# A change to a kernel

A Trainium2 kernel in Tile for eight cores. Each change is traced through the code before it is run; then its result is given, and at the end why.

## The inputs

From the reference program:

~~~python
kernel_name = 'mk_xattn_ffn_d1_seqx_r4_282c24'
~~~

The reference program's inputs, by name, type and shape, before any split over the cores:

~~~text
x: bfloat16 [32, 256, 256]
ctx_1024: bfloat16 [32, 120, 256]
L0_xattn_Wq: bfloat16 [256, 256]
L0_xattn_Wk: bfloat16 [256, 256]
L0_xattn_Wv: bfloat16 [256, 256]
L0_xattn_Wp: bfloat16 [256, 256]
L0_xattn_bp: bfloat16 [256]
L0_ffn_norm_weight: bfloat16 [256]
L0_ffn_router_weight: bfloat16 [16, 256]
L0_ffn_router_bias: bfloat16 [16]
L0_ffn_fc1_weight: bfloat16 [16, 1024, 256]
L0_ffn_fc1_bias: bfloat16 [16, 1024]
L0_ffn_fc2_weight: bfloat16 [16, 256, 1024]
L0_ffn_fc2_bias: bfloat16 [16, 256]
~~~

## The kernel

This version passes the check below. Parts that the changes do not touch are left out, as marked.

~~~python
# ... lines 1 to 4 stand in the diff
BF = mybir.dt.bfloat16
F32 = mybir.dt.float32
F16 = mybir.dt.float16
I32 = mybir.dt.int32
U32 = mybir.dt.uint32
CORES = ("core_a", "core_b", "hbm")
GROUP = [list(range(8))]
# ... lines 12 to 19 stand in the diff
        "ctx_1024": (CORES, None, None),
        "L0_ffn_fc1_weight": (CORES, None, None),
        "L0_ffn_fc1_bias": (CORES, None),
        "L0_ffn_fc2_weight": (CORES, None, None),
        "L0_ffn_fc2_bias": (CORES, None),
    }
def kernel(tc, ins, outs):
    nc = tc.nc
    V, S, G, T = nc.vector, nc.scalar, nc.gpsimd, nc.tensor
# ... lines 29 to 35 stand in the diff
            return pp.tile(shape, dt, name=name, tag="m", bufs=4)
# ... lines 37 to 59 stand in the diff
        nc.sync.dma_start(out=rb[:], in_=ins["L0_ffn_router_bias"].rearrange("(o d) -> o d", o=1))
        wn = sb.tile([128, 4, 2048], BF, name="wn", tag="wnsel")
        w1n = [wn[:, e].rearrange("p (c d) -> p c d", c=8) for e in range(2)]
        w2n = [wn[:, 2 + e].rearrange("p (c f) -> p c f", c=2) for e in range(2)]
        b1 = sb.tile([128, 2, 8], BF, name="b1")
        b1f = sb.tile([128, 2, 8], F32, name="b1f")
        b2 = sb.tile([1, 2, 256], BF, name="b2")
        for e in range(2):
            nc.sync.dma_start(out=w1n[e], in_=ins["L0_ffn_fc1_weight"][e].rearrange("(p c) d -> p c d", c=8))
# ... lines 69 to 86 stand in the diff
        V.tensor_scalar(out=pm[:, 0:1], in0=pidx[:], scalar1=16, scalar2=None, op0=ALU.bitwise_and)
        V.tensor_scalar(out=pm[:, 1:2], in0=pidx[:], scalar1=0x38, scalar2=7, op0=ALU.bitwise_and, op1=ALU.logical_shift_left)
        V.tensor_scalar(out=pm[:, 2:3], in0=pidx[:], scalar1=7, scalar2=None, op0=ALU.bitwise_and)
        pmf = sb.tile([128, 4], F32, name="pmf")
        V.tensor_copy(pmf[:, 0:3], pm[:, 0:3])
        meo = sb.tile([128, 2], F32, name="meo")
        V.tensor_scalar(out=meo[:, 0:1], in0=pmf[:, 0:1], scalar1=-1.0 / 16, scalar2=1.0, op0=ALU.mult, op1=ALU.add)
        V.tensor_scalar(out=meo[:, 1:2], in0=pmf[:, 0:1], scalar1=1.0 / 16, scalar2=None, op0=ALU.mult)
        ctxT = sb.tile([128, 2, 4, 120], BF, name="ctxT")
        for c in range(2):
            tp = m_ps([128, 4, 120], BF, "ctp")
            for b in range(4):
                T.transpose(tp[:, b, :], ctx[:, b, c * 128:(c + 1) * 128], ident[0:120, 0:120])
            S.copy(ctxT[:, c], tp[:])
        kT = sb.tile([128, 2, 2, 480], BF, name="kT")
        for oc in range(2):
            kp = m_ps([128, 480], F32, "kp")
            for kc in range(2):
                T.matmul(kp[:], lhsT=wk_[:, kc, oc * 128:(oc + 1) * 128], rhs=ctxT[:, kc].rearrange("p b s -> p (b s)"), start=(kc == 0), stop=(kc == 1))
            V.tensor_scalar(out=kT[:, oc, 0], in0=kp[:], scalar1=meo[:, 0:1], scalar2=None, op0=ALU.mult)
            S.activation(out=kT[:, oc, 1], in_=kp[:], func=AF.Copy, scale=meo[:, 1:2])
        wqc = sb.tile([128, 2, 256], BF, name="wqc")
        cm = m_ps([128, 256], F32, "cm")
        for kc in range(2):
            T.matmul(cm[:], lhsT=onesb[:], rhs=wq[:, kc], start=(kc == 0), stop=(kc == 1))
        for kc in range(2):
            V.scalar_tensor_tensor(out=wqc[:, kc], in0=cm[:], scalar=-1.0 / 256, in1=wq[:, kc], op0=ALU.mult, op1=ALU.add)
# ... lines 114 to 126 left out
        G.memset(vz[:, :, :, 16:17], 1.0)
        pb = [None] * 4
        def stage_q(b):
# ... lines 130 to 137 left out
            tp = m_ps([128, 2, 256], BF, "xtp")
# ... lines 139 to 154 left out
        def stage_v(b):
            vp = m_ps([120, 256], F32, "vp")
            for kc in range(2):
                T.matmul(vp[:], lhsT=ctxT[:, kc, b, :], rhs=wv[:, kc], start=(kc == 0), stop=(kc == 1))
            V.tensor_copy(vz[:, b, :, 0:16], vp[:].rearrange("p (h d) -> p h d", d=16))
        smT = sb.tile([128, 2, 18], F32, name="smT")
        wr = sb.tile([128, 2, 16], F32, name="wr")
        wrb = sb.tile([128, 2, 2, 16], BF, name="wrb")
        Rv = sb.tile([128, 16], F32, name="Rv")
# ... lines 164 to 168 left out
        def stage_router():
            tp = m_ps([128, 2, 18], BF, "smtp")
# ... lines 171 to 184 left out
            rp = m_ps([128, 16], F32, "wnorm")
            for c in range(2):
                T.matmul(rp[:], lhsT=onesf[:], rhs=sq[:, c], start=(c == 0), stop=(c == 1))
            rs = sb.tile([128, 16], F32, name="rs")
            V.tensor_scalar(out=rs[:], in0=rp[:], scalar1=16.2 * 16.2, scalar2=1e-12, op0=ALU.mult, op1=ALU.add)
            G.tensor_tensor(out=Rv[:], in0=rs[:], in1=half[:], op=ALU.pow)
            wp_ps = m_ps([128, 2, 256], BF, "wptp")
            for dc in range(2):
                for kc in range(2):
                    T.transpose(wp_ps[:, dc, kc * 128:(kc + 1) * 128], wpx[:, kc, dc * 128:(dc + 1) * 128], ident[:])
            V.tensor_copy(wpT[:], wp_ps[:])
            pw = m_ps([128, 2, 16], F32, "pw")
            for kc in range(2):
                n = 0
                for dc in range(2):
                    for a in range(2):
                        T.matmul(pw[:, kc, :], lhsT=wpT[:, dc, kc * 128:(kc + 1) * 128], rhs=wrb[:, dc, a, :], start=(n == 0), stop=(n == 3))
# ... lines 202 to 204 left out
            split(wpx[:, :, 256:272], wpx[:, :, 272:288], pws[:])
            bpT = sb.tile([128, 2], BF, name="bpT")
            V.tensor_copy(bpT[:], smT[:, :, 17])
            bw = m_ps([1, 16], F32, "bw")
            n = 0
            for dc in range(2):
                for a in range(2):
                    T.matmul(bw[:], lhsT=bpT[:, dc:dc + 1], rhs=wrb[:, dc, a, :], start=(n == 0), stop=(n == 3))
# ... lines 213 to 216 left out
            rbp = m_ps([128, 16], F32, "rbp")
            T.matmul(rbp[:], lhsT=onesb[0:1, :], rhs=rb[:], start=True, stop=True)
            V.tensor_copy(rbb[:], rbp[:])
        rsum = sb.tile([128, 8, 16], F32, name="rsum")
        OT = sb.tile([128, 8, 2, 128], BF, name="OT", tag="otres")
        x1 = sb.tile([128, 8, 256], F32, name="x1")
        st2 = sb.tile([128, 8, 6], F32, name="st2")
        mv2 = sb.tile([128, 8, 2], F32, name="mv2")
        u2 = sb.tile([128, 8], F32, name="u2")
# ... lines 226 to 231 stand in the diff
            for oc in range(2):
                for hf in range(2):
                    sp = s_ps("sp")
                    for par in range(2):
                        for ii in range(2):
                            r0 = 32 * (2 * hf + ii)
                            T.matmul(sp[0:120, ii, par * 256:(par + 1) * 256], lhsT=kT[r0:r0 + 32, oc, par, b * 120:(b + 1) * 120], rhs=qT[r0:r0 + 32, oc, b * 256:(b + 1) * 256], start=True, stop=True)
                    h0 = oc * 8 + hf * 4
                    S.activation(out=P[:, h0:h0 + 4, :], in_=sp[0:120].rearrange("p a (c q) -> p (a c) q", c=2), func=AF.Exp, scale=SCALE)
            pb[b] = P
        def stage_o(b):
            P = pb[b]
            for h2 in range(2):
                t = 2 * b + h2
                op = m_ps([128, 16, 17], F32, "op")
                for h in range(16):
                    T.matmul(op[:, h, :], lhsT=P[:, h, h2 * 128:(h2 + 1) * 128], rhs=vz[:, b, h, :], start=True, stop=True)
                On = wk.tile([128, 16, 16], BF, name="On")
                V.reciprocal(rsum[:, t, :], op[:, :, 16])
                V.tensor_tensor(out=On[:], in0=op[:, :, 0:16], in1=rsum[:, t, :].unsqueeze(2).to_broadcast([128, 16, 16]), op=ALU.mult)
                ot = m_ps([128, 2, 128], BF, "otp")
                for c in range(2):
                    T.transpose(ot[:, c, :], On[:, c * 8:(c + 1) * 8, :].rearrange("p h d -> p (h d)"), ident[:])
                V.tensor_copy(OT[:, t], ot[:])
        def stage_x1(t):
            xp = m_ps([128, 288], F32, "xp")
            T.matmul(xp[:], lhsT=onesb[0:1, :], rhs=bpx[:], start=True, stop=False)
            for c in range(2):
                T.matmul(xp[:], lhsT=xT[:, c, t * 128:(t + 1) * 128], rhs=ix[:, c], start=False, stop=False)
            for c in range(2):
                T.matmul(xp[:], lhsT=OT[:, t, c, :], rhs=wpx[:, c], start=False, stop=(c == 1))
            S.copy(x1[:, t, :], xp[:, 0:256])
            V.bn_stats(out=st2[:, t, :], in_=xp[:, 0:256])
            V.bn_aggr(out=mv2[:, t, :], in_=st2[:, t, :])
            V.tensor_reduce(out=rl[:, t, :], in_=xp[:, 256:288].rearrange("p (a e) -> p e a", a=2), axis=AX.X, op=ALU.add)
            G.tensor_scalar(out=u2[:, t:t + 1], in0=mv2[:, t, 1:2], scalar1=1.0 + EPS, scalar2=EPS * EPS, op0=ALU.mult, op1=ALU.add)
            G.tensor_tensor(out=s2[:, t:t + 1], in0=u2[:, t:t + 1], in1=mhalf[:, t:t + 1], op=ALU.pow)
            V.tensor_scalar(out=lg[:, t, :], in0=rl[:, t, :], scalar1=s2[:, t:t + 1], scalar2=None, op0=ALU.mult)
            V.tensor_scalar(out=rows[:, t, 0:256], in0=x1[:, t, :], scalar1=mv2[:, t, 0:1], scalar2=s2[:, t:t + 1], op0=ALU.subtract, op1=ALU.mult)
# ... lines 271 to 275 left out
        def stage_prob(t0, n):
            ts = slice(t0, t0 + n)
            V.tensor_tensor(out=lb[:, ts], in0=lg[:, ts], in1=rbb[:].unsqueeze(1).to_broadcast([128, n, 16]), op=ALU.add)
            V.tensor_reduce(out=mx[:, ts], in_=lb[:, ts], axis=AX.X, op=ALU.max)
            V.tensor_tensor(out=lb[:, ts], in0=lb[:, ts], in1=mx[:, ts].unsqueeze(2).to_broadcast([128, n, 16]), op=ALU.subtract)
            S.activation(out=pe[:, ts], in_=lb[:, ts], func=AF.Exp)
# ... lines 282 to 414 stand in the diff
                    for dc in range(2):
                        T.transpose(tp[:, dc, :], gt[:, e, g, dc * 128:(dc + 1) * 128], ident[:])
# ... lines 417 to 423 stand in the diff
                    for k in range(2):
                        fc = 2 * f2 + k
# ... lines 426 to 478 stand in the diff
~~~

## The check

Each version is built for the chip and then run in the instruction-level simulator with its race detector on. The run must end, and the outputs must be finite and agree with the reference within bounds. A version can fail by a data race, a semaphore race, a deadlock, NaN or inf, wrong values, a read of memory that it has not written, or a refusal by the build. The simulator fills memory that was never written with NaN and refuses most reads of bytes that still belong to an earlier tile. Tile gives a tile its slot at its first write; tiles of one tag take their slots in the order in which the code first writes them, while other ready work may be reordered; a deadlock over slots is found when the kernel is built.

## Change 1, to the kernel above

~~~diff
--- before.py
+++ after.py
@@ -1,4 +1,6 @@
+import concourse.replica_groups as rgs
 from concourse import mybir, bass
+from concourse.libnrt import PhysicalAddress
 AF = mybir.ActivationFunctionType
 ALU = mybir.AluOpType
 AX = mybir.AxisListType
@@ -12,8 +14,9 @@
 SCALE = 0.25
 EPS = 1e-5
 ROW = 272
-YROW = 264
-NROUNDS = 7
+YROW = 260
+NROUNDS = 6
+FIRST = (0.02, 0.05, 0.075, 0.095, 0.115, 0.14, 0.2)
 def input_shard_spec():
     return {
         "x": (CORES, None, None),
@@ -29,7 +32,7 @@
     out = outs[0]
     pid = V.partition_id()
     zrows = nc.dram_tensor("zrows", [8, 128, 8, ROW], BF)
-    ydr = [nc.dram_tensor(f"ydr{e}", [8, 128, 4, YROW], BF) for e in range(2)]
+    ydr = [nc.dram_tensor(f"ydr{e}", [4097, YROW], BF) for e in range(2)]
     with tc.sbuf_pool(name="sb", bufs=1) as sb, tc.sbuf_pool(name="wk", bufs=2) as wk, \
             tc.psum_pool(name="ps", bufs=1) as pp:
         def m_ps(shape, dt=F32, name="m"):
@@ -37,23 +40,25 @@
         def s_ps(name="s"):
             return pp.tile([128, 2, 512], F32, name=name, tag="s", bufs=2)
         xt = sb.tile([128, 4, 2, 256], BF, name="xt")
-        xin = ins["x"]
-        for b in range(4):
-            nc.sync.dma_start(out=xt[:, b], in_=xin[b].rearrange("(p h) d -> p h d", h=2))
         wq = sb.tile([128, 2, 256], BF, name="wq")
         wk_ = sb.tile([128, 2, 256], BF, name="wk_")
         wv = sb.tile([128, 2, 256], BF, name="wv")
         wpx = sb.tile([128, 2, 288], BF, name="wpx")
         ctx = sb.tile([120, 4, 256], BF, name="ctx")
         small = sb.tile([18, 256], BF, name="small")
+        xin = ins["x"]
+        wsrc = lambda n: ins["L0_xattn_" + n].rearrange("(c k) m -> k c m", c=2)
         nc.scalar.dma_start(out=ctx[:], in_=ins["ctx_1024"].rearrange("b s d -> s b d"))
-        nc.scalar.dma_start(out=wk_[:], in_=ins["L0_xattn_Wk"].rearrange("(c k) m -> k c m", c=2))
-        nc.scalar.dma_start(out=wq[:], in_=ins["L0_xattn_Wq"].rearrange("(c k) m -> k c m", c=2))
-        nc.scalar.dma_start(out=wv[:], in_=ins["L0_xattn_Wv"].rearrange("(c k) m -> k c m", c=2))
-        nc.scalar.dma_start(out=wpx[:, :, 0:256], in_=ins["L0_xattn_Wp"].rearrange("(c k) m -> k c m", c=2))
-        nc.sync.dma_start(out=small[0:16, :], in_=ins["L0_ffn_router_weight"][:, :])
-        nc.sync.dma_start(out=small[16:17, :], in_=ins["L0_ffn_norm_weight"].rearrange("(o d) -> o d", o=1))
-        nc.sync.dma_start(out=small[17:18, :], in_=ins["L0_xattn_bp"].rearrange("(o d) -> o d", o=1))
+        nc.sync.dma_start(out=xt[:, 0], in_=xin[0].rearrange("(p h) d -> p h d", h=2))
+        nc.scalar.dma_start(out=wk_[:], in_=wsrc("Wk"))
+        nc.sync.dma_start(out=wq[:], in_=wsrc("Wq"))
+        for b in range(1, 4):
+            nc.sync.dma_start(out=xt[:, b], in_=xin[b].rearrange("(p h) d -> p h d", h=2))
+        nc.scalar.dma_start(out=wv[:], in_=wsrc("Wv"))
+        nc.scalar.dma_start(out=small[0:16, :], in_=ins["L0_ffn_router_weight"][:, :])
+        nc.scalar.dma_start(out=small[16:17, :], in_=ins["L0_ffn_norm_weight"].rearrange("(o d) -> o d", o=1))
+        nc.scalar.dma_start(out=small[17:18, :], in_=ins["L0_xattn_bp"].rearrange("(o d) -> o d", o=1))
+        nc.sync.dma_start(out=wpx[:, :, 0:256], in_=wsrc("Wp"))
         bpx = sb.tile([1, 288], BF, name="bpx")
         nc.sync.dma_start(out=bpx[:, 0:256], in_=ins["L0_xattn_bp"].rearrange("(o d) -> o d", o=1))
         rb = sb.tile([1, 16], BF, name="rb")
@@ -69,18 +74,18 @@
             nc.sync.dma_start(out=w2n[e], in_=ins["L0_ffn_fc2_weight"][e].rearrange("(c p) f -> p c f", c=2))
         nc.sync.dma_start(out=b1[:], in_=ins["L0_ffn_fc1_bias"].rearrange("e (p c) -> p e c", c=8))
         nc.sync.dma_start(out=b2[:], in_=ins["L0_ffn_fc2_bias"].rearrange("(o e) d -> o e d", o=1))
+        onesb = sb.tile([128, 128], BF, name="onesb")
+        V.memset(onesb[:], 1.0)
         onesf = sb.tile([128, 128], F32, name="onesf")
         V.memset(onesf[:], 1.0)
-        onesb = sb.tile([128, 128], BF, name="onesb")
-        V.memset(onesb[:], 1.0)
+        ident = sb.tile([128, 128], BF, name="ident")
+        G.affine_select(out=ident[:], in_=onesb[:], pattern=[[-1, 128]], compare_op=ALU.is_equal, fill=0.0, base=0, channel_multiplier=1)
         identf = sb.tile([128, 128], F32, name="identf")
         G.affine_select(out=identf[:], in_=onesf[:], pattern=[[-1, 128]], compare_op=ALU.is_equal, fill=0.0, base=0, channel_multiplier=1)
-        ident = sb.tile([128, 128], BF, name="ident")
-        G.tensor_copy(ident[:], identf[:])
         ix = sb.tile([128, 2, 288], BF, name="ix")
         G.memset(ix[:, :, 0:256], 0.0)
         for c in range(2):
-            G.tensor_copy(ix[:, c, c * 128:(c + 1) * 128], identf[:])
+            G.tensor_copy(ix[:, c, c * 128:(c + 1) * 128], ident[:])
         pidx = sb.tile([128, 1], I32, name="pidx")
         G.iota(pidx[:], pattern=[[0, 1]], base=0, channel_multiplier=1)
         pm = sb.tile([128, 4], I32, name="pm")
@@ -226,6 +231,8 @@
         s2 = sb.tile([128, 8], F32, name="s2")
         rl = sb.tile([128, 8, 16], F32, name="rl")
         lg = sb.tile([128, 8, 16], F32, name="lg")
+        lge = sb.tile([128, 16, 8], F32, name="lge")
+        x1r = sb.tile([128, 8, 256], F32, name="x1r")
         rows = sb.tile([128, 8, ROW], BF, name="rows")
         def stage_s(b):
             P = wk.tile([120, 16, 256], BF, name="P", tag="big")
@@ -282,133 +289,263 @@
             V.tensor_reduce(out=sm[:, ts], in_=pe[:, ts], axis=AX.X, op=ALU.add)
             V.reciprocal(rs_[:, ts], sm[:, ts])
             V.tensor_tensor(out=rows[:, ts, 256:272], in0=pe[:, ts], in1=rs_[:, ts].unsqueeze(2).to_broadcast([128, n, 16]), op=ALU.mult)
+        def stage_rot(b):
+            for g in range(4):
+                u0 = 2 * (b ^ g)
+                gsl = slice(32 * g, 32 * g + 32)
+                V.tensor_copy(lge[gsl, :, u0:u0 + 2], lg[gsl, 2 * b:2 * b + 2, :].rearrange("p t e -> p e t"))
         stage_q(0)
+        stage_q(1)
         stage_s(0)
         stage_v(0)
+        stage_q(2)
+        stage_q(3)
+        stage_s(1)
+        stage_o(0)
+        stage_v(1)
         stage_router()
-        for b in range(1, 4):
-            stage_q(b)
-            stage_s(b)
-            stage_v(b)
-            stage_o(b - 1)
-            stage_x1(2 * b - 2)
-            stage_x1(2 * b - 1)
-            if b == 2:
-                stage_prob(0, 4)
+        stage_v(2)
+        stage_v(3)
+        stage_s(2)
+        stage_o(1)
+        stage_x1(0)
+        stage_x1(1)
+        stage_rot(0)
+        stage_s(3)
+        stage_o(2)
+        stage_x1(2)
+        stage_x1(3)
+        stage_rot(1)
         stage_o(3)
+        stage_x1(4)
+        stage_x1(5)
+        stage_rot(2)
         stage_x1(6)
         stage_x1(7)
-        fin = sb.tile([128, 8, 2048], BF, name="fin")
+        stage_rot(3)
+        bd = sb.tile([128, 128], F32, name="bd")
+        V.memset(bd[:], 0.0)
+        V.memset(bd[0:64, 0:64], 1.0)
+        V.memset(bd[64:128, 64:128], 1.0)
+        bdp = sb.tile([128, 128], BF, name="bdp")
+        V.tensor_copy(bdp[:], bd[:])
+        bdn = sb.tile([128, 128], BF, name="bdn")
+        V.tensor_scalar(out=bdn[:], in0=bd[:], scalar1=-1.0, scalar2=None, op0=ALU.mult)
+        tri = sb.tile([128, 128], BF, name="tri")
+        G.affine_select(out=tri[:], in_=bdp[:], pattern=[[1, 128]], compare_op=ALU.is_gt, fill=0.0, base=0, channel_multiplier=-1)
+        Re = sb.tile([128, 1], F32, name="Re")
+        for e in range(2):
+            ps_ = slice(64 * e, 64 * e + 64)
+            V.tensor_copy(Re[ps_], Rv[ps_, bass.ds(pid * 2 + e, 1)])
+        NT = 7
+        NDV = 4
+        k7 = sb.tile([128, NT], F32, name="k7")
+        G.iota(k7[:], pattern=[[1, NT]], base=1, channel_multiplier=0, allow_small_or_imprecise_dtypes=True)
+        ftab = sb.tile([128, NT], F32, name="ftab")
+        for k in range(NT):
+            V.memset(ftab[:, k:k + 1], FIRST[k])
+        dfirst = sb.tile([128, NT], F32, name="dfirst")
+        edges = (-1.0,) + FIRST + (1.0,)
+        for k in range(NT):
+            V.memset(dfirst[:, k:k + 1], edges[k + 1] - edges[k])
+        dwid = sb.tile([128, NT], F32, name="dwid")
+        for k in range(NT):
+            V.memset(dwid[:, k:k + 1], (edges[k + 2] - edges[k + 1]) - (edges[k + 1] - edges[k]))
+        thr = sb.tile([128, NT], F32, name="thr")
+        V.memset(thr[:, 0:NDV], 511.5)
+        V.memset(thr[:, NDV:NT], -7169.0)
+        T1 = sb.tile([128, NT], F32, name="T1")
+        V.tensor_scalar(out=T1[:], in0=ftab[:], scalar1=Re[:], scalar2=None, op0=ALU.mult)
+        sv = sb.tile([128, 4, 128], F16, name="sv")
+        G.iota(sv[:], pattern=[[1, 4], [4, 128]], base=0, channel_multiplier=0, allow_small_or_imprecise_dtypes=True)
+        scol = sb.tile([128, 4], F32, name="scol")
+        G.iota(scol[:], pattern=[[1, 4]], base=0, channel_multiplier=4, allow_small_or_imprecise_dtypes=True)
+        scolh = sb.tile([128, 4], F32, name="scolh")
+        V.tensor_scalar(out=scolh[:], in0=scol[:], scalar1=0.5, scalar2=None, op0=ALU.add)
+        cu = sb.tile([128, 4], F16, name="cu")
+        V.tensor_copy(cu[:, 0:2], pmf[:, 1:3])
+        V.tensor_scalar(out=cu[:, 2:4], in0=pmf[:, 1:3], scalar1=-1.0, scalar2=None, op0=ALU.mult)
+        oneb = sb.tile([16, 16], F32, name="oneb")
+        V.memset(oneb[:], 1.0)
+        bd16 = sb.tile([16, 16], F32, name="bd16")
+        G.affine_select(out=bd16[:], in_=oneb[:], pattern=[[0, 16]], compare_op=ALU.is_ge, fill=0.0, base=-8, channel_multiplier=1)
+        em = sb.tile([16, 2], F32, name="em")
+        V.tensor_copy(em[:, 1:2], bd16[:, 0:1])
+        V.tensor_scalar(out=em[:, 0:1], in0=bd16[:, 0:1], scalar1=-1.0, scalar2=1.0, op0=ALU.mult, op1=ALU.add)
+        tri16 = sb.tile([16, 16], F32, name="tri16")
+        sh16 = sb.tile([16, 16], F32, name="sh16")
+        V.tensor_scalar(out=tri16[:, 0:8], in0=oneb[:, 0:8], scalar1=em[:, 0:1], scalar2=None, op0=ALU.mult)
+        V.tensor_scalar(out=tri16[:, 8:16], in0=oneb[:, 0:8], scalar1=em[:, 1:2], scalar2=None, op0=ALU.mult)
+        G.affine_select(out=tri16[:], in_=tri16[:], pattern=[[1, 16]], compare_op=ALU.is_gt, fill=0.0, base=0, channel_multiplier=-1)
+        G.affine_select(out=sh16[:], in_=tri16[:], pattern=[[-1, 16]], compare_op=ALU.is_equal, fill=0.0, base=1, channel_multiplier=1)
+        V.tensor_tensor(out=sh16[:], in0=identf[0:16, 0:16], in1=sh16[:], op=ALU.subtract)
+        rcol = sb.tile([16, 1], F32, name="rcol")
+        rci = sb.tile([16, 1], I32, name="rci")
+        V.tensor_scalar(out=rci[:], in0=pidx[0:16], scalar1=7, scalar2=9, op0=ALU.bitwise_and, op1=ALU.logical_shift_left)
+        V.tensor_copy(rcol[:], rci[:])
+        iopos = sb.tile([128, 128], BF, name="iopos")
+        G.iota(iopos[:], pattern=[[1, 128]], base=0, channel_multiplier=0, allow_small_or_imprecise_dtypes=True)
+        posc = sb.tile([128, 2], F32, name="posc")
+        G.iota(posc[:, 0:1], pattern=[[0, 1]], base=0, channel_multiplier=1, allow_small_or_imprecise_dtypes=True)
+        V.tensor_scalar(out=posc[:, 1:2], in0=posc[:, 0:1], scalar1=-4096.0, scalar2=None, op0=ALU.add)
+        nullr = sb.tile([1, YROW], BF, name="nullr")
+        V.memset(nullr[:], 0.0)
+        V.memset(nullr[:, 257:258], -1.0)
+        for e in range(2):
+            nc.sync.dma_start(out=ydr[e][4096:4097, :], in_=nullr[:])
+        fin = sb.tile([128, 8, 8, 256], BF, name="fin")
+        G.memset(fin[:], 0.0)
         L = sb.tile([128, 128], F32, name="L")
-        ball = sb.tile([1, 8, 128], F32, name="ball")
-        with tc.collective(replica_groups=GROUP, shared_outs=[L[:], zrows[:], ball[:], ydr[0][:], ydr[1][:], fin[:]], sems=6) as cc:
+        SN = sb.tile([16, 16], F32, name="SN")
+        yv = [ydr[e][0:4096, :].rearrange("(r p g) f -> p r (g f)", r=8, g=4) for e in range(2)]
+        with tc.collective(replica_groups=GROUP, shared_outs=[L[:], zrows[:], SN[:], ydr[0][:], ydr[1][:], fin[:]], sems=9) as cc:
             lgt = m_ps([128, 128], F32, "lgt")
-            lge = sb.tile([128, 16, 8], F32, name="lge")
-            V.tensor_copy(lge[:], lg[:].rearrange("p t e -> p e t"))
             T.transpose(lgt[:], lge[:].rearrange("p e t -> p (e t)"), identf[:])
             lgs = sb.tile([128, 128], F32, name="lgs")
             V.tensor_copy(lgs[:], lgt[:])
             i0 = cc.remote_dma_broadcast_einops(L[:], lgs[:], remote_sem=cc.sems[0], rearrange="R (S e t) f -> S (e R t) f", sizes={"e": 2, "t": 8})
-            stage_prob(4, 4)
+            stage_prob(0, 8)
             zr = zrows[:].rearrange("r p t f -> p r (t f)")
             i1 = cc.remote_dma_broadcast_einops(zr, rows[:].rearrange("p t f -> p (t f)"), remote_sem=cc.sems[1], repeat="R p f -> S p R f")
+            for g in range(4):
+                gsl = slice(32 * g, 32 * g + 32)
+                if g == 0:
+                    nc.sync.dma_start(out=x1r[gsl], in_=x1[gsl])
+                else:
+                    for v in range(4):
+                        w = v ^ g
+                        nc.sync.dma_start(out=x1r[gsl, 2 * v:2 * v + 2], in_=x1[gsl, 2 * w:2 * w + 2])
             cc.wait_inc(cc.sems[0], i0, acquire=[L[:]])
-            bd = sb.tile([128, 128], F32, name="bd")
-            V.memset(bd[:], 0.0)
-            V.memset(bd[0:64, 0:64], 1.0)
-            V.memset(bd[64:128, 64:128], 1.0)
-            tri = sb.tile([128, 128], F32, name="tri")
-            G.affine_select(out=tri[:], in_=bd[:], pattern=[[1, 128]], compare_op=ALU.is_gt, fill=0.0, base=0, channel_multiplier=-1)
-            kv = sb.tile([128, 7], F32, name="kv")
-            G.iota(kv[:], pattern=[[1, 7]], base=1, channel_multiplier=0, allow_small_or_imprecise_dtypes=True)
             lo = sb.tile([128, 1], F32, name="lo")
-            step = sb.tile([128, 1], F32, name="step")
-            for e in range(2):
-                ps_ = slice(64 * e, 64 * e + 64)
-                V.tensor_scalar(out=lo[ps_], in0=Rv[ps_, bass.ds(pid * 2 + e, 1)], scalar1=-1.0, scalar2=None, op0=ALU.mult)
-                V.tensor_scalar(out=step[ps_], in0=Rv[ps_, bass.ds(pid * 2 + e, 1)], scalar1=2.0 / 8, scalar2=None, op0=ALU.mult)
-            Tt = sb.tile([128, 7], F32, name="Tt")
-            cnt = sb.tile([128, 7], F32, name="cnt")
-            junk = sb.tile([128, 128], F32, name="junk")
-            ge = sb.tile([128, 7], F32, name="ge")
-            nge = sb.tile([128, 1], F32, name="nge")
+            V.tensor_scalar(out=lo[:], in0=Re[:], scalar1=-1.0, scalar2=None, op0=ALU.mult)
+            Tt = T1
+            wid = None
             for r in range(NROUNDS):
-                V.tensor_scalar(out=Tt[:], in0=kv[:], scalar1=step[:], scalar2=lo[:], op0=ALU.mult, op1=ALU.add)
-                for k in range(7):
-                    V.tensor_scalar(out=junk[:], in0=L[:], scalar1=Tt[:, k:k + 1], scalar2=0.0, op0=ALU.is_ge, op1=ALU.add, accum_out=cnt[:, k:k + 1])
-                tot = m_ps([128, 7], F32, "tot")
-                T.matmul(tot[:], lhsT=bd[:], rhs=cnt[:], start=True, stop=True)
-                V.tensor_scalar(out=ge[:], in0=tot[:], scalar1=511.5, scalar2=0.0, op0=ALU.is_ge, op1=ALU.add, accum_out=nge[:])
-                V.scalar_tensor_tensor(out=lo[:], in0=nge[:], scalar=step[:], in1=lo[:], op0=ALU.mult, op1=ALU.add)
-                V.tensor_scalar(out=step[:], in0=step[:], scalar1=0.125, scalar2=None, op0=ALU.mult)
+                cnt = wk.tile([128, NT], BF, name="cnt")
+                for k in range(NT):
+                    if k < NDV:
+                        junk = wk.tile([128, 128], BF, name=f"junk{k}")
+                        V.tensor_scalar(out=junk[:], in0=L[:], scalar1=Tt[:, k:k + 1], scalar2=0.0, op0=ALU.is_ge, op1=ALU.add, accum_out=cnt[:, k:k + 1])
+                    else:
+                        junk = wk.tile([128, 128], BF, name=f"junk{k}")
+                        S.activation(out=junk[:], in_=L[:], func=AF.Sign, bias=Tt[:, k:k + 1], scale=-1.0, accum_out=cnt[:, k:k + 1])
+                tot = m_ps([128, NT], F32, "tot")
+                T.matmul(tot[:, 0:NDV], lhsT=bdp[:], rhs=cnt[:, 0:NDV], start=True, stop=True)
+                T.matmul(tot[:, NDV:NT], lhsT=bdn[:], rhs=cnt[:, NDV:NT], start=True, stop=True)
+                ge = wk.tile([128, NT], F32, name="ge")
+                nge = wk.tile([128, 1], F32, name="nge")
+                if r == 0:
+                    V.tensor_tensor(out=ge[:], in0=tot[:], in1=thr[:], op=ALU.is_ge)
+                    jk = wk.tile([128, NT], F32, name="jk")
+                    ac = sb.tile([128, 2], F32, name="ac")
+                    V.scalar_tensor_tensor(out=jk[:], in0=ge[:], scalar=1.0, in1=dfirst[:], op0=ALU.mult, op1=ALU.mult, accum_out=ac[:, 0:1])
+                    jk2 = wk.tile([128, NT], F32, name="jk2")
+                    V.scalar_tensor_tensor(out=jk2[:], in0=ge[:], scalar=1.0, in1=dwid[:], op0=ALU.mult, op1=ALU.mult, accum_out=ac[:, 1:2])
+                    st = sb.tile([128, NROUNDS], F32, name="st")
+                    V.tensor_scalar(out=lo[:], in0=ac[:, 0:1], scalar1=Re[:], scalar2=lo[:], op0=ALU.mult, op1=ALU.add)
+                    V.tensor_scalar(out=ac[:, 1:2], in0=ac[:, 1:2], scalar1=edges[1] - edges[0], scalar2=Re[:], op0=ALU.add, op1=ALU.mult)
+                    for q in range(1, NROUNDS):
+                        V.tensor_scalar(out=st[:, q:q + 1], in0=ac[:, 1:2], scalar1=8.0 ** -q, scalar2=None, op0=ALU.mult)
+                else:
+                    V.scalar_tensor_tensor(out=ge[:], in0=tot[:], scalar=1.0, in1=thr[:], op0=ALU.mult, op1=ALU.is_ge, accum_out=nge[:])
+                    V.scalar_tensor_tensor(out=lo[:], in0=nge[:], scalar=st[:, r:r + 1], in1=lo[:], op0=ALU.mult, op1=ALU.add)
+                if r + 1 < NROUNDS:
+                    Tt = wk.tile([128, NT], F32, name="Tt")
+                    V.tensor_scalar(out=Tt[:], in0=k7[:], scalar1=st[:, r + 1:r + 2], scalar2=lo[:], op0=ALU.mult, op1=ALU.add)
             M = sb.tile([128, 128], F32, name="M")
-            V.tensor_scalar(out=M[:], in0=L[:], scalar1=lo[:], scalar2=None, op0=ALU.is_ge)
+            nb_ = sb.tile([128, 1], BF, name="nb_")
+            V.tensor_scalar(out=M[:], in0=L[:], scalar1=lo[:], scalar2=0.0, op0=ALU.is_ge, op1=ALU.add, accum_out=nb_[:])
             C = sb.tile([128, 128], F32, name="C")
             V.tensor_tensor_scan(out=C[:], data0=M[:], data1=M[:], initial=0.0, op0=ALU.add, op1=ALU.bypass)
             bxp = m_ps([128, 1], F32, "bxp")
-            T.matmul(bxp[:], lhsT=tri[:], rhs=C[:, 127:128], start=True, stop=True)
-            Bx = sb.tile([128, 2], F32, name="Bx")
+            T.matmul(bxp[:], lhsT=tri[:], rhs=nb_[:], start=True, stop=True)
+            Bx = sb.tile([128, 3], F32, name="Bx")
             V.tensor_copy(Bx[:, 0:1], bxp[:])
-            V.tensor_tensor(out=Bx[:, 1:2], in0=Bx[:, 0:1], in1=C[:, 127:128], op=ALU.add)
-            C16 = sb.tile([128, 130], F16, name="C16")
-            V.tensor_scalar(out=C16[:, 0:128], in0=C[:], scalar1=Bx[:, 0:1], scalar2=2047.0, op0=ALU.add, op1=ALU.min)
-            V.tensor_copy(C16[:, 128:130], pmf[:, 1:3])
-            sv = sb.tile([128, 4, 128], F16, name="sv")
-            G.iota(sv[:], pattern=[[1, 4], [4, 128]], base=0, channel_multiplier=0, allow_small_or_imprecise_dtypes=True)
-            scol = sb.tile([128, 4], F32, name="scol")
-            G.iota(scol[:], pattern=[[1, 4]], base=0, channel_multiplier=4, allow_small_or_imprecise_dtypes=True)
+            V.tensor_tensor(out=Bx[:, 1:2], in0=Bx[:, 0:1], in1=nb_[:], op=ALU.add)
+            V.tensor_copy(Bx[:, 2:3], nb_[:])
+            C16 = sb.tile([128, 128], F16, name="C16")
+            N16 = sb.tile([128, 128], F16, name="N16")
             oh1 = sb.tile([128, 4, 128], F16, name="oh1")
-            oh = sb.tile([128, 4, 128], F16, name="oh")
+            oh2 = sb.tile([128, 4, 128], F16, name="oh2")
+            V.tensor_scalar(out=oh2[:], in0=sv[:], scalar1=Bx[:, 0:1], scalar2=None, op0=ALU.is_ge)
+            V.tensor_scalar(out=C16[:], in0=C[:], scalar1=Bx[:, 0:1], scalar2=2047.0, op0=ALU.add, op1=ALU.min)
             V.tensor_scalar(out=oh1[:], in0=sv[:], scalar1=Bx[:, 1:2], scalar2=None, op0=ALU.is_ge)
-            V.scalar_tensor_tensor(out=oh[:], in0=sv[:], scalar=Bx[:, 0:1], in1=oh1[:], op0=ALU.is_ge, op1=ALU.subtract)
-            idxin = sb.tile([128, 2, 4], F32, name="idxin")
+            V.tensor_scalar(out=N16[:], in0=C16[:], scalar1=-1.0, scalar2=None, op0=ALU.mult)
+            acc = sb.tile([128, 2, 4], F32, name="acc")
+            v_i = sb.tile([128, 2, 4], I32, name="v_i")
+            w_i = sb.tile([128, 2, 4], I32, name="w_i")
+            rowi = sb.tile([128, 2, 4], I32, name="rowi")
+            idxf = sb.tile([128, 2, 4], F32, name="idxf")
             ct = sb.tile([128, 2, 4, 2], F32, name="ct")
-            rowi = sb.tile([128, 2, 4], I32, name="rowi")
-            rowf = sb.tile([128, 2, 4], F32, name="rowf")
-            qpos = sb.tile([128, 2, 4], F32, name="qpos")
+            ctu = sb.tile([128, 2, 2], F32, name="ctu")
+            cti = sb.tile([128, 2, 4], I32, name="cti")
+            ctp = m_ps([128, 2, 4, 2], F32, "ctp")
             gt = sb.tile([128, 2, 4, ROW], BF, name="gt")
             zflat = zrows[:].rearrange("r p t f -> (r p t) f")
+            gps = []
             for e in range(2):
+                es = slice(64 * e, 64 * e + 64)
+                gp = m_ps([128, 4, 128], F32, "gp")
+                gps.append(gp)
                 for g in range(4):
-                    gp = m_ps([128, 130], F32, "gp")
-                    T.matmul(gp[:], lhsT=oh[64 * e:64 * e + 64, g, :], rhs=C16[64 * e:64 * e + 64, :], start=True, stop=True)
-                    V.tensor_scalar(out=junk[:], in0=gp[:, 0:128], scalar1=scol[:, g:g + 1], scalar2=0.0, op0=ALU.is_le, op1=ALU.add, accum_out=idxin[:, e, g:g + 1])
-                    V.tensor_copy(ct[:, e, g, :], gp[:, 128:130])
-                V.scalar_tensor_tensor(out=rowf[:, e], in0=idxin[:, e], scalar=8.0, in1=ct[:, e, :, 0], op0=ALU.mult, op1=ALU.add)
-                V.tensor_tensor(out=rowf[:, e], in0=rowf[:, e], in1=ct[:, e, :, 1], op=ALU.add)
-                V.tensor_copy(rowi[:, e], rowf[:, e])
-                V.scalar_tensor_tensor(out=qpos[:, e], in0=ct[:, e, :, 1], scalar=128.0, in1=ct[:, e, :, 0], op0=ALU.mult, op1=ALU.add)
-                V.tensor_tensor(out=qpos[:, e], in0=qpos[:, e], in1=idxin[:, e], op=ALU.add)
-            bxt = m_ps([1, 128], F32, "bxt")
-            T.transpose(bxt[:], Bx[:, 0:1], identf[:])
-            bxs = sb.tile([1, 128], F32, name="bxs")
-            V.tensor_copy(bxs[:], bxt[:])
-            i2 = cc.remote_dma_broadcast_einops(ball[:], bxs[:], remote_sem=cc.sems[2], repeat="R p f -> S p R f")
+                    T.matmul(gp[:, g, :], lhsT=oh2[es, g, :], rhs=C16[es, :], start=True, stop=False)
+                    T.matmul(gp[:, g, :], lhsT=oh1[es, g, :], rhs=N16[es, :], start=False, stop=True)
+                    T.matmul(ctp[:, e, g, :], lhsT=oh2[es, g, :], rhs=cu[es, 0:2], start=True, stop=False)
+                    T.matmul(ctp[:, e, g, :], lhsT=oh1[es, g, :], rhs=cu[es, 2:4], start=False, stop=True)
+            for e in range(2):
+                gp = gps[e]
+                for g in range(4):
+                    junk = wk.tile([128, 128], BF, name=f"jc{g}")
+                    if g % 2 == 0:
+                        V.tensor_scalar(out=junk[:], in0=gp[:, g, :], scalar1=scol[:, g:g + 1], scalar2=0.0, op0=ALU.is_le, op1=ALU.add, accum_out=acc[:, e, g:g + 1])
+                    else:
+                        S.activation(out=junk[:], in_=gp[:, g, :], func=AF.Sign, bias=scolh[:, g:g + 1], scale=-1.0, accum_out=acc[:, e, g:g + 1])
+                if e == 0:
+                    V.tensor_copy(ct[:], ctp[:])
+                    V.tensor_scalar(out=ctu[:], in0=ct[:, :, 1::2, 1], scalar1=512.0, scalar2=None, op0=ALU.add)
+                    V.tensor_copy(cti[:], ct[:, :, :, 0])
+                V.scalar_tensor_tensor(out=v_i[:, e, 0::2], in0=acc[:, e, 0::2], scalar=8.0, in1=ct[:, e, 0::2, 1], op0=ALU.mult, op1=ALU.add)
+                V.scalar_tensor_tensor(out=v_i[:, e, 1::2], in0=acc[:, e, 1::2], scalar=4.0, in1=ctu[:, e, :], op0=ALU.mult, op1=ALU.add)
+                V.tensor_scalar(out=w_i[:, e], in0=v_i[:, e], scalar1=7, scalar2=6, op0=ALU.logical_shift_right, op1=ALU.bitwise_and)
+                V.tensor_tensor(out=w_i[:, e], in0=w_i[:, e], in1=v_i[:, e], op=ALU.bitwise_xor)
+                V.tensor_tensor(out=rowi[:, e], in0=w_i[:, e], in1=cti[:, e], op=ALU.add)
             cc.wait_inc(cc.sems[1], i1, acquire=[zrows[:]])
             for e in range(2):
                 for g in range(4):
                     G.indirect_dma_start(out=gt[:, e, g, :], out_offset=None, in_=zflat, in_offset=bass.IndirectOffsetOnAxis(ap=rowi[:, e, g:g + 1].bitcast(U32), axis=0))
+                V.tensor_copy(idxf[:, e, 0::2], acc[:, e, 0::2])
+                V.tensor_scalar(out=idxf[:, e, 1::2], in0=acc[:, e, 1::2], scalar1=0.5, scalar2=64.0, op0=ALU.mult, op1=ALU.add)
+            bxt = m_ps([1, 2, 128], F32, "bxt")
+            T.transpose(bxt[:, 0, :], Bx[:, 0:1], identf[:])
+            T.transpose(bxt[:, 1, :], Bx[:, 2:3], identf[:])
+            bxs = sb.tile([1, 16, 2, 8], F32, name="bxs")
+            V.tensor_copy(bxs[:].rearrange("o a v u -> o v a u"), bxt[:].rearrange("o v (a u) -> o v a u", u=8))
+            i2 = cc.remote_dma_broadcast_einops(SN[:], bxs[:].rearrange("o a v u -> o (a v u)"), remote_sem=cc.sems[2], rearrange="R o (e S v) -> S (o e R) v", sizes={"e": 2, "v": 16})
             V.tensor_copy(b1f[:], b1[:])
             w1T = [sb.tile([128, 2, 8, 128], BF, name=f"w1T{e}") for e in range(2)]
             w2T = [sb.tile([128, 8, 256], BF, name=f"w2T{e}") for e in range(2)]
-            for e in range(2):
+            def stage_w(e):
                 for dc in range(2):
                     tp = m_ps([128, 8, 128], BF, "w1tp")
                     for fc in range(8):
                         T.transpose(tp[:, fc, :], w1n[e][:, fc, dc * 128:(dc + 1) * 128], ident[:])
-                    S.activation(out=w1T[e][:, dc], in_=tp[:], func=AF.Copy, scale=smT[:, dc, 16:17])
+                    if e == 0:
+                        S.activation(out=w1T[e][:, dc], in_=tp[:], func=AF.Copy, scale=smT[:, dc, 16:17])
+                    else:
+                        V.tensor_scalar(out=w1T[e][:, dc], in0=tp[:], scalar1=smT[:, dc, 16:17], scalar2=None, op0=ALU.mult)
                 w2v = w2n[e].rearrange("p c (f k) -> p c k f", k=8)
                 for hf in range(2):
                     tp = m_ps([128, 4, 256], BF, "w2tp")
                     for f4 in range(4):
                         for dc in range(2):
                             T.transpose(tp[:, f4, dc * 128:(dc + 1) * 128], w2v[:, dc, hf * 4 + f4, :], ident[:])
-                    S.copy(w2T[e][:, hf * 4:hf * 4 + 4, :], tp[:])
+                    (S.copy if e == 0 else V.tensor_copy)(w2T[e][:, hf * 4:hf * 4 + 4, :], tp[:])
             ysb = [sb.tile([128, 4, YROW], BF, name=f"ysb{e}") for e in range(2)]
             gate = sb.tile([128, 2, 4], F32, name="gate")
             incs = []
+            stage_w(0)
             for e in range(2):
-                G.memset(ysb[e][:, :, 256:264], 0.0)
+                V.memset(ysb[e][:, :, 258:260], 0.0)
                 xe = wk.tile([128, 2, 512], BF, name="xe")
                 for g in range(4):
                     tp = m_ps([128, 2, 128], BF, "xetp")
@@ -417,7 +554,7 @@
                     V.tensor_copy(xe[:, :, g * 128:(g + 1) * 128], tp[:])
                 V.tensor_copy(gate[:, e], gt[:, e, :, bass.ds(pid * 2 + (256 + e), 1)].rearrange("p g o -> p (g o)"))
                 V.tensor_copy(ysb[e][:, :, 256], gate[:, e])
-                V.tensor_copy(ysb[e][:, :, 258:260].bitcast(F32), qpos[:, e].unsqueeze(2))
+                V.tensor_copy(ysb[e][:, :, 257], idxf[:, e])
                 hT = wk.tile([128, 8, 512], BF, name="hT", tag="big")
                 for f2 in range(4):
                     hp = s_ps("hp")
@@ -426,53 +563,78 @@
                         for dc in range(2):
                             T.matmul(hp[:, k, :], lhsT=w1T[e][:, dc, fc, :], rhs=xe[:, dc, :], start=(dc == 0), stop=(dc == 1))
                         S.activation(out=hT[:, fc, :], in_=hp[:, k, :], func=AF.Gelu, bias=b1f[:, e, fc:fc + 1], scale=1.0)
+                if e == 0:
+                    stage_w(1)
                 for g in range(4):
                     yp = m_ps([128, 256], F32, "yp")
                     T.matmul(yp[:], lhsT=onesb[0:1, :], rhs=b2[:, e, :], start=True, stop=False)
                     for fc in range(8):
                         T.matmul(yp[:], lhsT=hT[:, fc, g * 128:(g + 1) * 128], rhs=w2T[e][:, fc, :], start=False, stop=(fc == 7))
                     V.tensor_scalar(out=ysb[e][:, g, 0:256], in0=yp[:], scalar1=gate[:, e, g:g + 1], scalar2=None, op0=ALU.mult)
-                incs.append(cc.remote_dma_broadcast_einops(ydr[e][:].rearrange("r p g f -> p r (g f)"), ysb[e][:].rearrange("p g f -> p (g f)"), remote_sem=cc.sems[3 + e], repeat="R p f -> S p R f"))
-            cc.wait_inc(cc.sems[2], i2, acquire=[ball[:]])
-            stf = sb.tile([1, 2, 8], F32, name="stf")
+                incs.append(cc.remote_dma_broadcast_einops(yv[e], ysb[e][:].rearrange("p g f -> p (g f)"), remote_sem=cc.sems[3 + e], repeat="R p f -> S p R f"))
+            cc.wait_inc(cc.sems[2], i2, acquire=[SN[:]])
+            csp = m_ps([16, 8], F32, "csp")
+            T.matmul(csp[:], lhsT=tri16[:], rhs=SN[:, 8:16], start=True, stop=True)
+            cs = sb.tile([16, 8], F32, name="cs")
+            V.tensor_copy(cs[:], csp[:])
+            base = sb.tile([16, 8], F32, name="base")
+            V.scalar_tensor_tensor(out=base[:], in0=SN[:, 0:8], scalar=rcol[:], in1=cs[:], op0=ALU.add, op1=ALU.subtract)
+            dlp = m_ps([16, 8], F32, "dlp")
+            T.matmul(dlp[:], lhsT=sh16[:], rhs=base[:], start=True, stop=True)
+            dl = sb.tile([16, 8, 2], F32, name="dl")
+            nm = sb.tile([16, 8, 2], F32, name="nm")
             for e in range(2):
-                bview = ball[:].rearrange("o r (e c t) -> o e r (c t)", e=2, t=8)[:, e]
-                V.tensor_scalar(out=stf[:, e], in0=bview[:, :, bass.ds(pid * 8, 1)].rearrange("o r x -> o (r x)"), scalar1=384.0, scalar2=None, op0=ALU.min)
-            roff = sb.tile([1, 8], F32, name="roff")
-            G.iota(roff[:], pattern=[[512, 8]], base=0, channel_multiplier=0, allow_small_or_imprecise_dtypes=True)
-            V.tensor_tensor(out=stf[:], in0=stf[:], in1=roff[:].unsqueeze(1).to_broadcast([1, 2, 8]), op=ALU.add)
-            sti = sb.tile([1, 2, 8], I32, name="sti")
-            V.tensor_copy(sti[:], stf[:])
-            io16 = sb.tile([128, 1024], F16, name="io16")
-            G.iota(io16[:], pattern=[[1, 1024]], base=0, channel_multiplier=0, allow_small_or_imprecise_dtypes=True)
-            c1k = sb.tile([128, 8], F32, name="c1k")
-            G.iota(c1k[:], pattern=[[1024, 8]], base=0, channel_multiplier=0, allow_small_or_imprecise_dtypes=True)
+                V.tensor_scalar(out=dl[:, :, e], in0=dlp[:], scalar1=em[:, e:e + 1], scalar2=None, op0=ALU.mult)
+                V.tensor_scalar(out=nm[:, :, e], in0=SN[:, 8:16], scalar1=em[:, e:e + 1], scalar2=None, op0=ALU.mult)
+            H = sb.tile([16, 8, 128], F32, name="H")
+            V.tensor_tensor(out=H[:], in0=iopos[0:16].unsqueeze(1).to_broadcast([16, 8, 128]), in1=cs[:].unsqueeze(2).to_broadcast([16, 8, 128]), op=ALU.is_ge)
+            rwp = m_ps([128, 8, 2], F32, "rwp")
+            for u in range(8):
+                T.matmul(rwp[:, u, :], lhsT=H[:, u, :], rhs=dl[:, u, :], start=True, stop=True)
+            ttp = m_ps([128, 8, 2], F32, "ttp")
+            T.matmul(ttp[:].rearrange("p u e -> p (u e)"), lhsT=onesf[0:16, :], rhs=nm[:].rearrange("p u e -> p (u e)"), start=True, stop=True)
+            vld = sb.tile([128, 8, 2], F32, name="vld")
+            V.tensor_scalar(out=vld[:], in0=ttp[:], scalar1=posc[:, 0:1], scalar2=None, op0=ALU.is_gt)
+            lr = sb.tile([128, 8, 2], F32, name="lr")
+            V.scalar_tensor_tensor(out=lr[:], in0=rwp[:], scalar=posc[:, 1:2], in1=vld[:], op0=ALU.add, op1=ALU.mult)
+            lri = sb.tile([128, 8, 2], I32, name="lri")
+            V.tensor_scalar(out=lri[:], in0=lr[:], scalar1=4096.0, scalar2=None, op0=ALU.add)
             win = sb.tile([128, 2, 8, YROW], BF, name="win")
-            Sel = [sb.tile([128, 8, 1024], BF, name="Sel0"), sb.tile([128, 8, 1024], BF, name="Sel1", tag="wnsel")]
+            Sel = sb.tile([128, 2, 8, 128], BF, name="Sel")
             rel = sb.tile([128, 2, 8], F32, name="rel")
             for e in range(2):
                 cc.wait_inc(cc.sems[3 + e], incs[e], acquire=[ydr[e][:]])
-                yflat = ydr[e][:].rearrange("r p g f -> (r p g) f")
-                for k in range(8):
-                    eng = nc.sync
-                    r = eng.value_load(sti[0:1, e, k:k + 1], min_val=512 * k, max_val=512 * k + 384)
-                    eng.dma_start(out=win[:, e, k, :], in_=yflat[bass.ds(r, 128), :])
-                V.tensor_scalar(out=rel[:, e], in0=win[:, e, :, 258:260].bitcast(F32).rearrange("p k o -> p (k o)"), scalar1=c1k[:, bass.ds(pid, 1)], scalar2=None, op0=ALU.subtract)
-                for k in range(8):
-                    V.tensor_scalar(out=Sel[e][:, k, :], in0=io16[:], scalar1=rel[:, e, k:k + 1], scalar2=None, op0=ALU.is_equal)
+                for u in range(8):
+                    G.indirect_dma_start(out=win[:, e, u, :], out_offset=None, in_=ydr[e][:, :], in_offset=bass.IndirectOffsetOnAxis(ap=lri[:, u, e:e + 1].bitcast(U32), axis=0))
             gs = sb.tile([128, 8], F32, name="gs")
             rg_ = sb.tile([128, 8], F32, name="rg_")
-            res = sb.tile([128, 8, 256], BF, name="res", tag="otres")
-            for t in range(8):
+            def stage_c(u):
                 cp = m_ps([128, 257], F32, "cp")
                 for e in range(2):
-                    for k in range(8):
-                        T.matmul(cp[:], lhsT=Sel[e][:, k, t * 128:(t + 1) * 128], rhs=win[:, e, k, 0:257], start=(e == 0 and k == 0), stop=(e == 1 and k == 7))
-                V.tensor_scalar(out=gs[:, t:t + 1], in0=cp[:, 256:257], scalar1=1e-38, scalar2=None, op0=ALU.max)
-                V.reciprocal(rg_[:, t:t + 1], gs[:, t:t + 1])
-                V.scalar_tensor_tensor(out=res[:, t, :], in0=cp[:, 0:256], scalar=rg_[:, t:t + 1], in1=x1[:, t, :], op0=ALU.mult, op1=ALU.add)
-            i5 = cc.remote_dma_broadcast_einops(fin[:], res[:].rearrange("p t d -> p (t d)"), remote_sem=cc.sems[5], repeat="R p f -> S p R f")
-            cc.wait_inc(cc.sems[5], i5, acquire=[fin[:]])
-        for r in range(8):
-            eng = nc.sync if r % 2 == 0 else nc.scalar
-            eng.dma_start(out=out[4 * r:4 * r + 4].rearrange("b (p h) d -> p b (h d)", h=2), in_=fin[:, r, :].rearrange("p (b f) -> p b f", b=4))
+                    V.tensor_copy(rel[:, e, u:u + 1], win[:, e, u, 257:258])
+                    V.tensor_scalar(out=Sel[:, e, u, :], in0=iopos[:], scalar1=rel[:, e, u:u + 1], scalar2=None, op0=ALU.is_equal)
+                    T.matmul(cp[:], lhsT=Sel[:, e, u, :], rhs=win[:, e, u, 0:257], start=(e == 0), stop=(e == 1))
+                V.tensor_scalar(out=gs[:, u:u + 1], in0=cp[:, 256:257], scalar1=1e-38, scalar2=None, op0=ALU.max)
+                V.reciprocal(rg_[:, u:u + 1], gs[:, u:u + 1])
+                V.scalar_tensor_tensor(out=fin[:, 0, u, :], in0=cp[:, 0:256], scalar=rg_[:, u:u + 1], in1=x1r[:, u, :], op0=ALU.mult, op1=ALU.add)
+            for v in range(4):
+                stage_c(2 * v)
+                stage_c(2 * v + 1)
+                us = slice(2 * v, 2 * v + 2)
+                for arm in tc.SwitchCoreId([mybir.EngineType.Pool], n=128):
+                    rank = arm.logical % 8
+                    b0 = arm.logical - rank
+                    phys = rgs.logical_to_physical_core_id(b0)
+                    pa = PhysicalAddress.from_phys(phys)
+                    if rank != 0:
+                        cc.remote_dma(fin[:, rank, us, :], fin[:, 0, us, :], remote_sem=cc.sems[5 + v], pid=pa.pnc, routing_id=pa.rid, dma_engine_mask=rgs.get_dma_mask_from_physical(arm.pa.phys, phys))
+                    else:
+                        if v == 0:
+                            cc.wait_entry_barrier(synchronizes=[fin[:]])
+                        n = sum(bin(rgs.get_dma_mask_from_physical(rgs.logical_to_physical_core_id(b0 + k), arm.pa.phys)).count("1") for k in range(1, 8))
+                        cc.wait_inc(cc.sems[5 + v], n, acquire=[fin[:, :, us, :]])
+                for g in range(4):
+                    b = v ^ g
+                    eng = nc.sync if g % 2 == 0 else nc.scalar
+                    ov = out.rearrange("(r b) (p h) d -> p b r (h d)", b=4, h=2)
+                    eng.dma_start(out=ov[32 * g:32 * g + 32, b], in_=fin[32 * g:32 * g + 32, :, us, :].rearrange("p r h d -> p r (h d)"))
~~~

### Trace

1. The diff, hunk by hunk.
   - Imports and constants: YROW 260, NROUNDS 6, table FIRST.
   - `ydr` becomes [4097, 260].
   - Loads are reordered over the sync and scalar queues.
   - `ident` is selected directly from `onesb`.
   - New tile `x1r`, `lge` moved up; new `stage_rot`; stages reordered (tags "m", "s", "big").
   - Search: BF `cnt`, a Sign count on ScalarE, non-uniform first round.
   - Slot gather: `gp` and `ctp` in PSUM, integer row arithmetic.
   - Return path: `SN` [16,16], `lri`, indirect gathers into `win`, a 128-wide `Sel`.
   - Output: `fin` [128,8,8,256], sent to rank 0 on sems 5 to 8 of 9.

2. Loads and identity. Each moved slice keeps one writer: xt[:, 0] is loaded first and b = 1..3 later, and `wsrc` gives the same views. `onesb` is set before the `affine_select` that reads it. `ix` copies BF to BF. Closed.

3. Tag "big" has two slots. The order is P0 (stage_s(0)), P1 (stage_s(1)), stage_o(0) reading P0, then P2, stage_o(1), then P3, stage_o(2), stage_o(3). P2 is first written after the code's last reader of P0, and P3 after stage_o(1). `hT` comes later. stage_v(b) precedes stage_o(b) for 0, 1, 2 and 3. stage_router precedes stage_x1(0), which reads wpx columns 256:288. No slot cycle.

4. Rotation. `u0 = 2 * (b ^ g)`: for g=1, b=0 the source is columns 0:2 and the target 2:4. Over b = 0..3 each group fills all eight columns, so `lge` is complete. `x1r[gsl, 2v]` takes x1 at 2(v^g), the same map. The output writes b = v ^ g, again the same. Partition starts 0, 32, 64, 96 are quadrant starts.

5. Threshold, round 0. Is the Sign count equal to the is_ge count? There are 64 x 128 = 8192 logits per expert. Negated, it gives n_gt - n_lt: 512 above gives -7168, 511 gives -7170, and the threshold is -7169. Correct. `dfirst` sums to edges[n] + 1, so `lo` becomes edges[n]·Re. `dwid` sums to the width minus 1.02, and 1.02 is added back. Rounds 1 to 5 divide the width by 8 each. A 0.02 bin ends near 6e-7 of Re, against 2/8^7 = 9.5e-7 before. The first and last bins would end coarser, but logits with a top-sixteenth point near 1.5/16.2 = 0.095 fall mid-table.

6. BF `cnt` and `nb_` as accumulator outputs. Values are integers within ±128, exact in bf16, and PSUM sums are fp32. Does the builder refuse a bf16 accumulator output? The printed lines hold no such accumulation that passed, and the Trainium skill does not say. This stays open as a risk of refusal. `scalar_tensor_tensor` with `accum_out` is assumed to sum; that too is not shown by a printed line.

7. `tot`: two matmuls with start=True into disjoint columns of one bank. The Trainium skill's PSUM page says the flag clears bits, not data; neither column group accumulates later. Closed.

8. `gp` and `ctp`. Slots at this point: gp0, ctp, gp1, three of four "m" slots, first written in that order, and no later tile is needed to free them. Within gp each column group opens and closes before the next one. oh2·C16 + oh1·N16 leaves the single partition with start <= s < end, and the 2047 clamp cancels exactly.

9. Row tiles in `ctp`. e=0 multiplies partitions 0:64 and e=1 partitions 64:128, into one bank. The PSUM page of the Trainium skill warns that different row tiles must not write one bank at once, and queue order alone does not prevent it. Between the last e=0 write to ctp and the first e=1 write stand two 128-column matmuls into gp1 on the second row tile. MATMULs start and complete in program order, and the ctp write is two columns wide, so the e=0 write drains well before. That holds if the scheduler keeps the printed order. A detector that demands a semaphore could object, so this is a possible conflict and not a certain one.

10. Row arithmetic. Even g: 8·n_le + u. Odd g: the sum is 2·n_le - 128, so 4·sum + 512 + u gives the same. (v >> 7) & 6 is twice the token's quadrant; the xor undoes the rotation. `cti` adds R·1024, from (p & 0x38) << 7, exact in F16 up to 7168. For idx 40, u 3: v = 323, v >> 7 = 2, the xor gives 321, that is p 40, t 1 = 3 ^ 2. Correct. The highest row is 8191, in range.

11. `SN`. bxs is laid out (a, v, u) with a = 8e + core, matched by "(e S v)". Partition e·8 + R holds starts in 0:8 and counts in 8:16. `tri16` gives the exclusive prefix inside an expert half; `sh16` differences neighbours, including the zero at the block edge. H selects base[R] by telescoping, so row = 512R + start + pos - cs. Invalid positions give 0·x + 4096, the null row, written by `nullr`: zeros and index -1. Every (u, e) has 128 places for a mean of 64 tokens. A total above 512 by an unresolved tie is rare.

12. Uninitialised bytes in `ysb`? Columns 0:256, 256, 257 and 258:260 all have writers before the broadcast. `win` rows are gathered whole. `Sel` compares against `iopos`; index -1 matches nothing.

13. Operands. `base`, `lr`, `ge` and `vld` have at most one PSUM input. GpSimd touches only SBUF. The bitwise operations run on I32 tiles. Space: Sel0, Sel1 (16 KiB each, one shared with wn) and `io16` vanish; `x1r` (8 KiB), `H`, `Sel` and small tables come in. `fin` stays 32 KiB. Growth is not a concern.

14. Final transfer. Sems 5 + v reach 8, and nine are declared. Each v has its own semaphore, and rank 0 waits for the seven senders' mask popcounts, so no wait can be met by another v's increments. `G.memset(fin[:], 0.0)` precedes the collective, in which fin is a shared output; rank 0 also has `wait_entry_barrier`. Later senders write other `us` columns than the output DMA reads. Ranks other than 0 emit their own result in batches 0 to 3 and zeros in all the others. Whether those copies are compared is not printed, though the memset keeps them finite.

15. Weighing. The index maps, slots and semaphores close by computation. The riskiest new access is the remote write into rank 0's `fin`, closed by `cc.wait_inc(cc.sems[5 + v], n, ...)` and the entry barrier. Left over are the bf16 accumulators (refusal) and the two row tiles in ctp's bank (possible conflict), neither established by the printed lines. The forecast is a pass, with moderate confidence.

Verdict before the run: it passes the check (chance of passing: 66 in 100).

### Result

The version was refused by the build.

~~~text
ValueError: Not accumulating in float32! This might be a precision bug. Fix or silence `with nc.allow_low_precision(reason=...):`
~~~

## Trying a fix

Step 6 left this refusal open. "Not accumulating in float32!" fits the BF tile `cnt` used as `accum_out`. `cnt` and `nb_` both become F32, and so do their matmul partners: `bd` replaces `bdp`, while `bdn` and `tri` become F32, as the passing kernel paired such operands.

~~~diff
--- before.py
+++ after.py
@@ -328,10 +328,8 @@
         V.memset(bd[0:64, 0:64], 1.0)
         V.memset(bd[64:128, 64:128], 1.0)
-        bdp = sb.tile([128, 128], BF, name="bdp")
-        V.tensor_copy(bdp[:], bd[:])
-        bdn = sb.tile([128, 128], BF, name="bdn")
+        bdn = sb.tile([128, 128], F32, name="bdn")
         V.tensor_scalar(out=bdn[:], in0=bd[:], scalar1=-1.0, scalar2=None, op0=ALU.mult)
-        tri = sb.tile([128, 128], BF, name="tri")
-        G.affine_select(out=tri[:], in_=bdp[:], pattern=[[1, 128]], compare_op=ALU.is_gt, fill=0.0, base=0, channel_multiplier=-1)
+        tri = sb.tile([128, 128], F32, name="tri")
+        G.affine_select(out=tri[:], in_=bd[:], pattern=[[1, 128]], compare_op=ALU.is_gt, fill=0.0, base=0, channel_multiplier=-1)
         Re = sb.tile([128, 1], F32, name="Re")
         for e in range(2):
@@ -422,5 +420,5 @@
             wid = None
             for r in range(NROUNDS):
-                cnt = wk.tile([128, NT], BF, name="cnt")
+                cnt = wk.tile([128, NT], F32, name="cnt")
                 for k in range(NT):
                     if k < NDV:
@@ -431,5 +429,5 @@
                         S.activation(out=junk[:], in_=L[:], func=AF.Sign, bias=Tt[:, k:k + 1], scale=-1.0, accum_out=cnt[:, k:k + 1])
                 tot = m_ps([128, NT], F32, "tot")
-                T.matmul(tot[:, 0:NDV], lhsT=bdp[:], rhs=cnt[:, 0:NDV], start=True, stop=True)
+                T.matmul(tot[:, 0:NDV], lhsT=bd[:], rhs=cnt[:, 0:NDV], start=True, stop=True)
                 T.matmul(tot[:, NDV:NT], lhsT=bdn[:], rhs=cnt[:, NDV:NT], start=True, stop=True)
                 ge = wk.tile([128, NT], F32, name="ge")
@@ -454,5 +452,5 @@
                     V.tensor_scalar(out=Tt[:], in0=k7[:], scalar1=st[:, r + 1:r + 2], scalar2=lo[:], op0=ALU.mult, op1=ALU.add)
             M = sb.tile([128, 128], F32, name="M")
-            nb_ = sb.tile([128, 1], BF, name="nb_")
+            nb_ = sb.tile([128, 1], F32, name="nb_")
             V.tensor_scalar(out=M[:], in0=L[:], scalar1=lo[:], scalar2=0.0, op0=ALU.is_ge, op1=ALU.add, accum_out=nb_[:])
             C = sb.tile([128, 128], F32, name="C")
~~~

Every printed `accum_out` is now F32, and each affected matmul has two F32 operands. The counts stay exact integers, so thresholds and prefixes keep their values. Removing `bdp` saves 256 bytes per partition against 512 added by `bdn` and `tri`, so space hardly moves. The BF `junk` outputs beside the accumulators, the assumed sum of `scalar_tensor_tensor`, the row tiles of `ctp` and the remote output path were never run and could still fail. Chance of passing: 66 in 100.

The patched version failed with a data race.

~~~text
concourse.bass_interp.WorkerRaceCondition: Worker process crashed during simulation: 1 (exit code 1), 2 (exit code 1), 3 (exit code 1), 4 (exit code 1), 5 (exit code 1), 6 (exit code 1), 7 (exit code 1)
Worker 1 raised bass_rust.PsumBankConflict: PSUM bank conflict (core 0): PE WRITE(ctp_1123) and the earlier PE WRITE(ctp_1123) both use PSUM bank 1, partitions 0-31, and nothing orders them: the earlier instruction is PE instruction #713 and engine PE is only synchronized with PE instructions through #692. PSUM collision: two Tensor Engine matmuls from different row tiles (stationary operands at SBUF partitions 0 and 64, tiling mode 64x128) write the same PSUM bank quadrant (partitions 0-127 and 0-127) without ordering. The PE array runs different row tiles of one tiling mode concurrently; on  [cut]
[cut]
~~~

### A second try, on top of the first

The refusal is gone: the patched version built and ran, and the conflict it hid now shows, the one step 9 held possible. Both PE writes named are into `ctp_1123`, bank 1; instruction #713 is the earlier, and PE is synchronized only through #692. The message is cut. For e=0 `es` starts at partition 0, for e=1 at 64, so the `ctp` matmuls run on two row tiles, yet `ctp[:, e, g, :]` keeps both in one bank. The two `gp` tiles already differ. The change set this off by moving the columns out of `gp` into one shared tile. A repair has to give each row tile its own bank, since queue order does not separate them. A `ctp` per e does so within the four slots of tag "m".

~~~diff
--- before.py
+++ after.py
@@ -478,5 +478,5 @@
             ctu = sb.tile([128, 2, 2], F32, name="ctu")
             cti = sb.tile([128, 2, 4], I32, name="cti")
-            ctp = m_ps([128, 2, 4, 2], F32, "ctp")
+            ctps = []
             gt = sb.tile([128, 2, 4, ROW], BF, name="gt")
             zflat = zrows[:].rearrange("r p t f -> (r p t) f")
@@ -486,9 +486,11 @@
                 gp = m_ps([128, 4, 128], F32, "gp")
                 gps.append(gp)
+                ctp = m_ps([128, 4, 2], F32, "ctp")
+                ctps.append(ctp)
                 for g in range(4):
                     T.matmul(gp[:, g, :], lhsT=oh2[es, g, :], rhs=C16[es, :], start=True, stop=False)
                     T.matmul(gp[:, g, :], lhsT=oh1[es, g, :], rhs=N16[es, :], start=False, stop=True)
-                    T.matmul(ctp[:, e, g, :], lhsT=oh2[es, g, :], rhs=cu[es, 0:2], start=True, stop=False)
-                    T.matmul(ctp[:, e, g, :], lhsT=oh1[es, g, :], rhs=cu[es, 2:4], start=False, stop=True)
+                    T.matmul(ctp[:, g, :], lhsT=oh2[es, g, :], rhs=cu[es, 0:2], start=True, stop=False)
+                    T.matmul(ctp[:, g, :], lhsT=oh1[es, g, :], rhs=cu[es, 2:4], start=False, stop=True)
             for e in range(2):
                 gp = gps[e]
@@ -500,5 +502,6 @@
                         S.activation(out=junk[:], in_=gp[:, g, :], func=AF.Sign, bias=scolh[:, g:g + 1], scale=-1.0, accum_out=acc[:, e, g:g + 1])
                 if e == 0:
-                    V.tensor_copy(ct[:], ctp[:])
+                    for e2 in range(2):
+                        V.tensor_copy(ct[:, e2], ctps[e2][:])
                     V.tensor_scalar(out=ctu[:], in0=ct[:, :, 1::2, 1], scalar1=512.0, scalar2=None, op0=ALU.add)
                     V.tensor_copy(cti[:], ct[:, :, :, 0])
~~~

The matmuls on partitions 0:64 now write `gp` and `ctp` of e=0, those on 64:128 write the other pair, and live tiles never share a bank. Four tiles fill the four "m" slots exactly; the next, `bxt`, waits for the readers of one of them, which need no further slot, so no deadlock arises. `ct` is still filled before `ctu` and `cti` read it. The gathers, the return path and the remote writes into `fin` may hide a later race or wrong values. Chance of passing: 66 in 100.

The patched version passed the check.

The passing run confirms that F32 accumulators and one `ctp` per e satisfy the check; it was not made on a chip. `cnt` and `nb_` changed together, so neither is proven alone. The second patch cures the fault and adds no wait between the two row tiles; `bxt` now waits for the readers of one of the four tiles. "A repair has to give each row tile its own bank" is too strong: a synchronisation between the two row tiles is another cure. Given up are the change's BF operands in the `tot` and `bxp` matmuls, and one more "m" slot is taken. The printed lines show no further place to mend.

## Why change 1 failed

The rule comes from the message: the builder can refuse an accumulation whose output is not float32, unless the code permits it. Before the change, `cnt` was F32 and there was no Sign count on ScalarE, and the build raised nothing.

The second rule is in the PSUM page of the Trainium skill: different row tiles must not write one bank at the same time, and software has to keep them apart. Before the change, each e and g wrote a `gp` tile of its own, and live tiles never share a bank.

On a chip. The build refuses this version, so no program exists and nothing reaches a chip.

The trace in hindsight. Step 6 reached the place and asked the right question, "Does the builder refuse a bf16 accumulator output?", then left it "open as a risk of refusal". The check's list of failures names "a refusal by the build". The diff prints `cnt` and `nb_` as BF beside `accum_out`, and no printed line opens a permission around them. Exactness of the integers does not help, since the builder objects to the dtype. Step 15 then ranked as a mere leftover a refusal that any schedule would meet.

Step 9 suspected `ctp`, and the first try's run reported that conflict. Its argument from two intervening matmuls rested on issue order and drain time, and neither counts as a guard between row tiles. The patched version, with a bank for each e, passed. Step 5 also has a slip that did not matter here: 1.5/16.2 is about 0.093, not 0.095, which still lies mid-table.

To carry over. When a change narrows the tile behind an activation's `accum_out` from F32 to BF, look for `nc.allow_low_precision` around it before judging the values, because the builder's message objects to the dtype even where every count is exact. When matmuls of two row tiles of one tiling mode write the same PSUM bank quadrant, look for separate banks, a wait or an explicit drain, not for issue order.
